# A change to a kernel

A Trainium2 kernel in raw Bass. Each change is traced through the code before it is run; then its result is given, and at the end why.

## The inputs

From the reference program:

~~~python
kernel_name = 'mk_macaron_d1_jaxref_r8_b28879'
_drawn_inputs = setup_inputs
def setup_inputs(seed: int=0):
    np.random.seed(seed)
    _w = jnp.asarray
    def _L0_attn_setup():
        import jax, jax.numpy as jnp
        import numpy as np
        D_MODEL = 256
        D_HEAD = 128
        N_HEADS = 16
        D_LATENT = 64
        B = 2
        S = 256
        key = jax.random.key(seed)
        ks = jax.random.split(key, 6)
        sc = 0.02
        return {'x': jax.random.normal(ks[0], (B, S, D_MODEL), jnp.float32), 'W_down': jax.random.normal(ks[1], (D_LATENT, D_MODEL), jnp.float32) * sc, 'W_uk': jax.random.normal(ks[2], (N_HEADS * D_HEAD, D_LATENT), jnp.float32) * sc, 'W_uv': jax.random.normal(ks[3], (N_HEADS * D_HEAD, D_LATENT), jnp.float32) * sc, 'W_q': jax.random.normal(ks[4], (N_HEADS * D_HEAD, D_MODEL), jnp.float32) * sc, 'W_o': jax.random.normal(ks[5], (D_MODEL, N_HEADS * D_HEAD), jnp.float32) * sc}
    _L0_attn_in = _L0_attn_setup()
    def _L0_ffn_setup():
        import jax, jax.numpy as jnp
        import numpy as np
        import math
        NUM_EXPERTS = 12
        TOP_K = 2
        CAP_FACTOR = 1.25
        key = jax.random.key(seed)
        k0, k1, k2, k3, k4 = jax.random.split(key, 5)
        B, S, H, F = (4, 512, 256, 32)
        hidden_states = jax.random.normal(k0, (B, S, H), jnp.float32)
        gate_w = jax.random.normal(k1, (NUM_EXPERTS, H), jnp.float32) * 0.02
        w1 = jax.random.normal(k2, (NUM_EXPERTS, F, H), jnp.float32) * 0.02
        w2 = jax.random.normal(k3, (NUM_EXPERTS, H, F), jnp.float32) * 0.02
        w3 = jax.random.normal(k4, (NUM_EXPERTS, F, H), jnp.float32) * 0.02
        return dict(hidden_states=hidden_states, gate_w=gate_w, w1=w1, w2=w2, w3=w3)
    _L0_ffn_in = _L0_ffn_setup()
    _d = {'L0_attn_x': _L0_attn_in['x'], 'L0_attn_W_down': _L0_attn_in['W_down'], 'L0_attn_W_uk': _L0_attn_in['W_uk'], 'L0_attn_W_uv': _L0_attn_in['W_uv'], 'L0_attn_W_q': _L0_attn_in['W_q'], 'L0_attn_W_o': _L0_attn_in['W_o'], 'L0_ffn_gate_w': _L0_ffn_in['gate_w'], 'L0_ffn_w1': _L0_ffn_in['w1'], 'L0_ffn_w2': _L0_ffn_in['w2'], 'L0_ffn_w3': _L0_ffn_in['w3']}
    _x0 = _d['L0_attn_x']
    _d['L0_attn_x'] = jax.random.normal(jax.random.fold_in(jax.random.key(seed), 1), (2, 512, 256), dtype=_x0.dtype)
    del _x0
    return _d
def setup_inputs(seed=0):
    import zlib
    import numpy as np
    out = dict(_drawn_inputs(seed))
    spreads = {}
    factors = {'L0_attn_W_down': 7.206,
     'L0_attn_W_uk': 8.0,
     'L0_attn_W_uv': 6.324,
     'L0_attn_W_q': 8.0,
     'L0_attn_W_o': 6.436,
     'L0_ffn_gate_w': 8.0,
     'L0_ffn_w1': 8.0,
     'L0_ffn_w2': 8.0,
     'L0_ffn_w3': 8.0}
    for name, (base, spread) in spreads.items():
        noise = np.random.default_rng([zlib.crc32(name.encode()), seed]).standard_normal(out[name].shape)
        drawn = base * np.exp(spread * noise) if base else spread * noise
        out[name] = jnp.asarray(drawn.astype(out[name].dtype))
    for name, factor in factors.items():
        out[name] = (out[name] * factor).astype(out[name].dtype)
    return out
~~~

## The kernel

This version passes the check below. Parts that the changes do not touch are left out, as marked.

~~~python
import concourse.bass as bass
from concourse import mybir
from contextlib import ExitStack
def bass_macaron_moe_mla_moe(
    nc: bass.Bass,
    x_in: bass.AP,
    W_down: bass.AP,
    W_uk: bass.AP,
    W_uv: bass.AP,
    W_q: bass.AP,
    W_o: bass.AP,
    gate_w: bass.AP,
    w1: bass.AP,
    w2: bass.AP,
    w3: bass.AP,
    out: bass.AP,
):
    F32 = mybir.dt.float32
    BF16 = mybir.dt.bfloat16
    FP16 = mybir.dt.float16
    I32 = mybir.dt.int32
    ALU = mybir.AluOpType
    ACT = mybir.ActivationFunctionType
    AX = mybir.AxisListType
    P = 128
    B, SEQ, D = x_in.shape
    T = B * SEQ
    NB = T // P
    SB = SEQ // P
    DC = D // P
    HALF = T // 2
    HB = HALF // P
    E, F, _ = w1.shape
    EF = E * F
    FC = EF // P
    EPC = P // F
    CAP = -(-T * 5 // (E * 4))
    LAT = W_down.shape[0]
    H = W_uk.shape[0] // P
    NP = H // 2
    SCALE = 1.0 / float(P) ** 0.5
    EPS = 1e-5
    HUGE = 1.5e38
    FAR = 3.4e38
    HEAD_UNITS = [[(0, 2, 0), (0, 0, 3 * P)], [(0, 3, 0)], [(0, 1, 0), (1, 1, 2 * P)],
                  [(1, 2, 0), (1, 0, 3 * P)], [(1, 3, 0)]]
    HU = len(HEAD_UNITS)
    UNITS = 2 * HU
    LAST_UNIT = [2, 4]
    SCORE_BANK = [0, 1, 7, 2, 0, 1, 2, 0, 1, 7]
    HELD_BY = [-3, -2, -1, -4, 0, 1, 3, 4, 5, None]
    Y_BANK = [0, 1, 2, 3, 4, 6, 0, 1]
    XT_BANK = [[6, 7], [4, 7]]
    M_BANK = [4, 5, 4, 5]
    N_BANK = [7, 6, 5, 3]
    LAT_BANK = [2, 1]
    FIRST_QUERY_BANK = [4, 0]
    OUT_BANK = [2, 0, 1, 7, 3, 2, 5, 4]
    x_d = x_in.rearrange("b s d -> (b s) d").rearrange("(n p) d -> p n d", p=P)
    out_d = out.rearrange("b s d -> (b s) d").rearrange("(n p) d -> p n d", p=P)
    ctx = ExitStack()
    with ctx:
        def sb(name, shape, dt):
            return ctx.enter_context(nc.sbuf_tensor(name, shape, dt))
        def sem(name):
            return ctx.enter_context(nc.semaphore(name))
        ident = sb("ident", [P, P], F32)
        identb = sb("identb", [P, P], BF16)
        tri = sb("tri", [P, P], BF16)
        onesb = sb("onesb", [P, P], BF16)
        maskneg = sb("maskneg", [P, SB * P], BF16)
        rank_i = sb("rank_i", [P, NB, E], I32)
        rank = sb("rank", [P, NB, E], F32)
        sel = sb("sel", [P, FC, P], BF16)
        X = sb("X", [P, NB, D], F32)
        xn = sb("xn", [P, NB, D], F32)
        xT = sb("xT", [P, DC, HALF], F32)
        xT_hi = sb("xT_hi", [P, DC, T], FP16)
        xT_lo = sb("xT_lo", [P, DC, T], FP16)
        st = sb("st", [P, NB, 6], F32)
        mv = sb("mv", [P, NB, 2], F32)
# ... lines 82 to 90 left out
        def within_cT(size, dt):
            at = taken[0]
            taken[0] += size * (2 if dt == F32 else 1)
            assert taken[0] <= NP * 2 * NB * P
            piece = cT_flat[:, at:taken[0]]
            return piece.bitcast(F32) if dt == F32 else piece
        hT_hi = within_cT(FC * T, BF16).rearrange("p (j t) -> p j t", j=FC)
        hT_lo = within_cT(FC * T, BF16).rearrange("p (j t) -> p j t", j=FC)
# ... lines 99 to 137 left out
        c_lo = ffn_buf[:, :, :].rearrange("p a n -> p (a n)").bitcast(BF16).rearrange("p (i n c) -> p i n c", i=NP, n=NB)
        Mq = [sb("Mq_hi", [P, DC, H, LAT], BF16), sb("Mq_lo", [P, DC, H, LAT], BF16)]
        Nv = [sb("Nv_hi", [P, NP, D], BF16), sb("Nv_lo", [P, NP, D], BF16)]
        latT_hi = sb("latT_hi", [P, T], BF16)
# ... lines 142 to 152 left out
        bank = [ctx.enter_context(nc.psum_tensor(f"bank{i}", [P, 512], F32)) for i in range(8)]
# ... lines 154 to 200 left out
        n_lo = sem("n_lo")
# ... lines 202 to 205 left out
        u_ps = sem("u_ps")
        u_taken = sem("u_taken")
        u_hi = sem("u_hi")
        u_lo = sem("u_lo")
# ... lines 210 to 212 left out
        prob_ready = sem("prob_ready")
# ... lines 214 to 224 left out
        cT_early = sem("cT_early")
# ... lines 226 to 231 left out
        def weight_splits():
            for n, wT in enumerate((w1T, w3T)):
                for c in range(DC):
                    yield bank[2 * n + c][:, 0:EF], [t[:, c, :] for t in wT]
            yield bank[4][:, 0:2 * D], [t[:, 0:2, :].rearrange("p j d -> p (j d)") for t in w2T]
            yield bank[5][:, 0:D], [t[:, 2, :] for t in w2T]
            src = bank[5][:, D:D + DC * LAT].rearrange("p (c l) -> p c l", c=DC)
            yield src.unsqueeze(2).to_broadcast([P, DC, 2, LAT]), [t[:, :, :, :] for t in wdT]
        N_W = 2 * DC + 3
        GATE_AT = D + DC * LAT
        def turned_lat(part):
            return bank[6][:, :].bitcast(BF16).rearrange("p (n r l) -> p n r l", n=NB, r=2)[:, :, part, :]
        def tokens(t):
            return slice(t * HALF, (t + 1) * HALF)
        def blk(n):
            return slice(n * P, (n + 1) * P)
        def beyond(i, j):
            return isinstance(i, int) and i * UNITS + j >= NP * UNITS
        @block.sync
        def _(sp):
# ... lines 252 to 267 left out
            def transpose_context(i, first, until, done):
                for part, c in enumerate((c_hi, c_lo)):
                    sp.dma_start_transpose(cT[:, i, part, first:until, :],
                                           c[:, i, first:until, :].rearrange("p n c -> p (n c)")).then_inc(done, 16)
            for i in range(NP):
                for t in range(2):
                    for part, ready in enumerate((u_hi, u_lo)):
                        sp.wait_ge(ready, i * 2 + (t + 1))
                        for side in range(2):
                            sp.dma_start(uc[LAT * part:LAT * (part + 1), i * 2 + side:i * 2 + side + 1, tokens(t)],
                                         stage[LAT * side:LAT * (side + 1), part:part + 1, tokens(t)]).then_inc(u_moved[t], 16)
                if i >= 2:
                    sp.wait_ge(clo_ready, B + 2 * B * (i - 1))
# ... lines 281 to 292 left out
        def _(pool):
# ... lines 294 to 318 left out
            def wo_low(c, part):
                pool.wait_ge(wo_hi, 2 * c + part // 2 + 1)
                cols = slice(part * (H * P // 4), (part + 1) * (H * P // 4))
                nc.gpsimd.tensor_tensor(wo_hl[1][:, c, cols], wo[:, c, cols], wo_hl[0][:, c, cols], ALU.subtract).then_inc(wo_lo, 1)
# ... lines 323 to 364 left out
            def divide_context(i, side):
                for b in range(B):
                    of_head = slice(LAT * side, LAT * (side + 1))
                    pool.wait_ge(rsum_ready, i * (2 * B) + (side * B + b + 1))
                    pool.wait_ge(ctx_free, i * (2 * B) + (side * B + B + b + 1))
                    nc.gpsimd.tensor_tensor(cst[:, b, :, :], craw[:, b, :, 0:LAT],
                                            rsum[:, b, :].unsqueeze(2).to_broadcast([P, SB, LAT]), ALU.mult).then_inc(cst_ready, 1)
                    pool.wait_ge(cst_ready, i * (2 * B) + (side * B + b + 1))
                    hi, lo = (c[:, bass.ds(i, 1), SB * b:SB * (b + 1), of_head].rearrange("p i n l -> p (i n) l") for c in (c_hi, c_lo))
                    nc.gpsimd.tensor_copy(hi, cst[:, b, :, :]).then_inc(chi_ready, 1)
                    pool.wait_ge(chi_ready, i * (2 * B) + (side * B + b + 1))
                    nc.gpsimd.tensor_tensor(lo, cst[:, b, :, :], hi, ALU.subtract).then_inc(clo_ready, 1)
            def split_second_queries(i):
                pool.wait_ge(u_moved[1], i * 64)
                pool.wait_ge(u_taken, i)
                nc.gpsimd.tensor_copy(stage[:, 0, tokens(1)], u_raw[:, :]).then_inc(u_hi, 1)
                pool.wait_ge(u_hi, i * 2 + 2)
                nc.gpsimd.tensor_tensor(stage[:, 1, tokens(1)], u_raw[:, :], stage[:, 0, tokens(1)], ALU.subtract).then_inc(u_lo, 1)
            for i in range(NP - 1):
                split_second_queries(i + 1)
# ... lines 385 to 389 left out
        def _(act):
            act.dma_start(X[:, HB // 2:HB, :], x_d[:, HB // 2:HB, :]).then_inc(ld["x0"], 16)
            act.dma_start(w1n[:, :, :], w1.rearrange("e f d -> (e f) d").rearrange("(j p) d -> p j d", p=P)).then_inc(ld["w1"], 16)
            act.dma_start(X[:, HB:NB, :], x_d[:, HB:NB, :]).then_inc(ld["x1"], 16)
            def layernorm_std(i, t):
                act.wait_ge(var_ready[i], t + 1)
                half = slice(t * HB, (t + 1) * HB)
                nc.scalar.activation(std[:, half], ve[:, half], ACT.Sqrt).then_inc(std_ready[i], 1)
            def wo_high(c, half):
                act.wait_ge(ld[f"wo{c}"], 16)
                cols = slice(half * (H * P // 2), (half + 1) * (H * P // 2))
                nc.scalar.copy(wo_hl[0][:, c, cols], wo[:, c, cols]).then_inc(wo_hi, 1)
            def split_xT(L, t):
                for c in range(DC):
                    act.wait_ge(xT_ps[2 * L], DC * t + c + 1)
                    nc.scalar.copy(xT_hi[:, c, tokens(t)], bank[XT_BANK[t][c]][:, :]).then_inc(xThi_ready[2 * L], 1)
                if t == 0:
                    for c in range(DC):
                        nc.scalar.copy(xT[:, c, :], bank[XT_BANK[0][c]][:, :]).then_inc(xT_32[L], 1)
            def ffn(L):
                def copy_h1(s):
                    act.wait_ge(h_ps[L], s + 1)
                    if s >= 2:
                        act.wait_ge(z_ready[L], s - 1)
                    nc.scalar.copy(h1c[:, s % 2, :], bank[2 * (s % 2)][:, :]).then_inc(h1_ready[L], 1)
                def silu(s):
                    t, j = divmod(s, FC)
                    act.wait_ge(z_ready[L], s + 1)
                    nc.scalar.activation(g[:, j, tokens(t)], g[:, j, tokens(t)], ACT.Silu).then_inc(silu_ready[L], 1)
                def split_h(s):
                    t, j = divmod(s, FC)
                    act.wait_ge(hw_ready[L], s + 1)
                    nc.scalar.copy(hT_hi[:, j, tokens(t)], g[:, j, tokens(t)]).then_inc(hThi_ready[L], 1)
                copy_h1(0)
                if L == 0:
# ... lines 425 to 429 left out
                if L == 0:
                    wo_high(0, 1)
                act.wait_ge(dlt_ready[L], 1)
                nc.scalar.activation(share[:, 0, :], dlt[:, :], ACT.Tanh, scale=-0.5)
                nc.scalar.activation(share[:, 1, :], dlt[:, :], ACT.Tanh, scale=0.5).then_inc(share_ready[L], 1)
# ... lines 435 to 453 left out
            for k, (src, dst) in enumerate(weight_splits()):
                act.wait_ge(w_ps, N_W if k >= N_W - 2 else k + 1)
                nc.scalar.copy(dst[0], src).then_inc(w_hi, 1)
                if k == 2 * DC - 1:
                    split_xT(0, 0)
                    layernorm_std(0, 1)
            ffn(0)
            act.wait_ge(ld["wuv"], 16)
            nc.scalar.copy(wuv_hl[0][:, :, :], wuv[:, :, :]).then_inc(wuv_hi, 1)
            layernorm_std(1, 0)
            def split_fold(k):
                act.wait_ge(m_ps, k + 1)
                hg, c = divmod(k, DC)
                nc.scalar.activation(Mq[0][:, c, 8 * hg:8 * hg + 8, :].rearrange("p h l -> p (h l)"), bank[M_BANK[k]][:, :],
                                     ACT.Copy, scale=SCALE).then_inc(m_hi, 1)
            def split_tokens(k):
                t, c = divmod(k, DC)
                act.wait_ge(xT_ps[1], k + 1)
                nc.scalar.copy(xT_hi[:, c, tokens(t)], bank[k][:, :]).then_inc(xThi_ready[1], 1)
            def split_W_q(half):
                heads = slice(H // 4 * half, H // 4 * (half + 1))
                nc.scalar.copy(wq_hl[0][:, heads, :], wq[:, H // 2:H, :][:, heads, :]).then_inc(wq_hi, 1)
            split_fold(0)
            layernorm_std(1, 1)
            nc.scalar.activation(warm[:, :], ident[:, 0:1], ACT.Exp)
            act.wait_ge(woT_ready, 16 * 2 * DC)
            act.wait_ge(ld["wq"], 16)
            split_fold(1)
            for k in range(DC):
                split_tokens(k)
            split_W_q(0)
            def split_N(k):
                act.wait_ge(n_ps, k + 1)
                nc.scalar.copy(Nv[0][:, 2 * k:2 * k + 2, :].rearrange("p h d -> p (h d)"), bank[N_BANK[k]][:, :]).then_inc(n_hi, 1)
            def take_queries(i):
                act.wait_ge(u_lo, i * 2)
                act.wait_ge(u_ps, i * 2 + 2)
                nc.scalar.copy(u_raw[:, :], bank[7][:, :]).then_inc(u_taken, 1)
            def split_queries(i, t):
                if not isinstance(i, int):
                    act.wait_ge(u_moved[t], i * 64)
                act.wait_ge(u_ps, i * 2 + (t + 1))
                nc.scalar.copy(stage[:, 0, tokens(t)], bank[FIRST_QUERY_BANK[t] if isinstance(i, int) and i == 0 else 7][:, :]).then_inc(u_hi, 1)
            def exponent(i, j):
                u = j % UNITS
                act.wait_ge(max_ready, i * UNITS + (j + 1))
                for n, (b, q, at) in enumerate(HEAD_UNITS[u % HU]):
                    cols = slice(at, at + P * (q + 1))
                    last = nc.scalar.activation(prob[:, u % 2, cols], bank[SCORE_BANK[u]][:, cols], ACT.Exp,
                                                bias=nmax[:, u, n:n + 1], scale=-1.0)
                last.then_inc(prob_ready, 1)
            def split(i, j):
                act.wait_ge(pT_ps, i * UNITS + (j + 1))
                nc.scalar.copy(pT_hi[:, j % 2, :], bank[3 + j % 2][:, :]).then_inc(pThi_ready, 1)
            def attention_step(i, j, queries=True):
                if not beyond(i, j + 3):
                    exponent(i, j + 3)
                if queries and j == 1:
                    split_queries(i + 1, 0)
                if queries and j == 3:
                    take_queries(i + 1)
                if not beyond(i, j + 2):
                    split(i, j + 2)
            def split_latents(t):
                act.wait_ge(lat_ps, t + 1)
                nc.scalar.copy(latT_hi[:, tokens(t)], bank[LAT_BANK[t]][:, :]).then_inc(lat_hi, 1)
            split_N(0)
            for k in range(DC, 2 * DC):
                split_tokens(k)
            split_N(1)
            split_W_q(1)
            act.wait_ge(ld["wuk"], 16)
            nc.scalar.copy(wuk_hl[0], wuk[:, H // 2:H, :]).then_inc(wq_hi, 1)
            split_N(2)
            split_queries(0, 0)
            split_latents(0)
            split_queries(0, 1)
            split_latents(1)
            split_N(3)
            split_fold(2)
            exponent(0, 0)
            exponent(0, 1)
            split_fold(3)
            split(0, 0)
            exponent(0, 2)
            split(0, 1)
            attention_step(0, 0)
            with act.Fori(0, NP - 1) as i:
                for j in range(1, UNITS + 1):
                    attention_step(i, j)
            for j in range(1, UNITS - 2):
                attention_step(NP - 1, j, queries=False)
            def split_last_context(b):
                act.wait_ge(ctx_free, (H - 1) * B + B + b + 1)
                nc.scalar.copy(c_hi[:, NP - 1, SB * b:SB * (b + 1), LAT:2 * LAT], cst[:, b, :, :]).then_inc(chi_last, 1)
            split_last_context(0)
            split_last_context(1)
            layernorm_std(2, 0)
            split_xT(1, 0)
            layernorm_std(2, 1)
            ffn(1)
        @block.vector
        def _(dve):
            steps = [0]
            def link(ins):
                steps[0] += 1
                ins.then_inc(dve_step, 1)
                dve.wait_ge(dve_step, steps[0])
            def variances(i, t):
                half = range(HB * t, HB * (t + 1))
                if i == 0:
                    dve.wait_ge(ld[f"x{t}"], 16 * (2 - t))
                for n in half:
                    nc.vector.bn_stats(st[:, n, :], X[:, n, :]).then_inc(st_ready, 1)
                aggregate(i, t)
            def statistics(k, n, waited):
                dve.wait_ge(x_added[k], waited)
                nc.vector.bn_stats(st[:, bass.ds(n, 1), :].rearrange("p a s -> p (a s)"),
                                   X[:, bass.ds(n, 1), :].rearrange("p a d -> p (a d)")).then_inc(st_ready, 1)
            def aggregate(i, t):
                half = range(HB * t, HB * (t + 1))
                dve.wait_ge(st_ready, NB * i + HB * (t + 1))
                for n in half:
                    last = nc.vector.bn_aggr(mv[:, n, :], st[:, n, :])
                link(last)
                nc.vector.tensor_scalar_add(ve[:, HB * t:HB * (t + 1)], mv[:, HB * t:HB * (t + 1), 1], EPS).then_inc(var_ready[i], 1)
            def normalise_tokens(i, t):
                dve.wait_ge(std_ready[i], t + 1)
                link(nc.vector.reciprocal(rstd[:, HB * t:HB * (t + 1)], std[:, HB * t:HB * (t + 1)]))
                for n in range(HB * t, HB * (t + 1)):
                    nc.vector.tensor_scalar(xn[:, n, :], X[:, n, :], mv[:, n, 0:1], rstd[:, n:n + 1],
                                            ALU.subtract, ALU.mult).then_inc(xn_ready[i], 1)
            def split_xT(L):
                for c in range(DC):
                    dve.wait_ge(xThi_ready[2 * L], DC + c + 1)
                    nc.vector.tensor_tensor(xT_lo[:, c, tokens(1)], bank[XT_BANK[1][c]][:, :], xT_hi[:, c, tokens(1)],
                                            ALU.subtract).then_inc(xTlo_ready[2 * L], 1)
            def split_weights(ks):
                for k, (src, dst) in enumerate(weight_splits()):
                    if k in ks:
                        dve.wait_ge(w_hi, N_W if k >= N_W - 2 else k + 1)
                        nc.vector.tensor_tensor(dst[1], src, dst[0], ALU.subtract).then_inc(w_lo, 1)
            def over_experts(v):
                return v.unsqueeze(2).to_broadcast([P, NB, E])
            def choose(L, src, k):
                link(nc.vector.reduce_max(top[:, k, :], src, AX.X))
                link(nc.vector.tensor_tensor(eq[:, :, :], src, over_experts(top[:, k, :]), ALU.is_equal))
                link(nc.vector.tensor_tensor(tb[:, :, :], eq[:, :, :], rank[:, :, :], ALU.mult))
                link(nc.vector.reduce_max(tr[:, k, :], tb[:, :, :], AX.X))
                nc.vector.tensor_tensor(chosen[:, k, :, :], tb[:, :, :], over_experts(tr[:, k, :]),
                                        ALU.is_equal).then_inc(chosen_ready[L], 1)
                dve.wait_ge(chosen_ready[L], k + 1)
            def ffn(L):
                def product(s):
                    t, j = divmod(s, FC)
                    dve.wait_ge(h1_ready[L], s + 1)
                    nc.vector.tensor_tensor(g[:, j, tokens(t)], h1c[:, s % 2, :], bank[2 * (s % 2) + 1][:, :],
                                            ALU.mult).then_inc(z_ready[L], 1)
                def weigh(s):
                    t, j = divmod(s, FC)
                    dve.wait_ge(wexp_ps[L], s + 1)
                    dve.wait_ge(silu_ready[L], s + 1)
                    nc.vector.tensor_tensor(g[:, j, tokens(t)], g[:, j, tokens(t)], bank[5 + 2 * (s % 2)][:, :],
                                            ALU.mult).then_inc(hw_ready[L], 1)
                def split_h(s):
                    t, j = divmod(s, FC)
                    dve.wait_ge(hThi_ready[L], s + 1)
                    nc.vector.tensor_tensor(hT_lo[:, j, tokens(t)], g[:, j, tokens(t)], hT_hi[:, j, tokens(t)],
                                            ALU.subtract).then_inc(hTlo_dve[L], 1)
                product(0)
# ... lines 624 to 686 left out
            def split_fold(k):
                dve.wait_ge(m_hi, k + 1)
                hg, c = divmod(k, DC)
                hi, lo = (m[:, c, 8 * hg:8 * hg + 8, :].rearrange("p h l -> p (h l)") for m in Mq)
                nc.vector.scalar_tensor_tensor(out=lo, in0=bank[M_BANK[k]][:, :], scalar=SCALE, in1=hi,
                                               op0=ALU.mult, op1=ALU.subtract).then_inc(m_lo, 1)
            def split_tokens(k):
                t, c = divmod(k, DC)
                dve.wait_ge(xThi_ready[1], k + 1)
                nc.vector.tensor_tensor(xT_lo[:, c, tokens(t)], bank[k][:, :], xT_hi[:, c, tokens(t)],
                                        ALU.subtract).then_inc(xTlo_ready[1], 1)
            for k in range(2):
# ... lines 699 to 701 left out
            def split_N(k):
                dve.wait_ge(n_hi, k + 1)
                hi, lo = (m[:, 2 * k:2 * k + 2, :].rearrange("p h d -> p (h d)") for m in Nv)
                nc.vector.tensor_tensor(lo, bank[N_BANK[k]][:, :], hi, ALU.subtract).then_inc(n_lo, 1)
            def split_queries(i, t):
                dve.wait_ge(u_hi, i * 2 + (t + 1))
                nc.vector.tensor_tensor(stage[:, 1, tokens(t)], bank[FIRST_QUERY_BANK[t] if isinstance(i, int) and i == 0 else 7][:, :], stage[:, 0, tokens(t)],
                                        ALU.subtract).then_inc(u_lo, 1)
            def row_max(i, j):
                u = j % UNITS
                dve.wait_ge(const_step, 2)
                dve.wait_ge(s_ps, i * UNITS + (j + 1))
                parts = HEAD_UNITS[u % HU]
                src = bank[SCORE_BANK[u]]
                for n, (b, q, at) in enumerate(parts):
                    last = nc.vector.tensor_tensor_reduce(
                        out=src[:, at:at + P * (q + 1)], in0=src[:, at:at + P * (q + 1)], in1=maskneg[:, SEQ - P * (q + 1):SEQ],
                        scale=-1.0, scalar=FAR, op0=ALU.add, op1=ALU.min, accum_out=nmax[:, u, n:n + 1])
                last.then_inc(max_ready, 1)
            def split(i, j):
                dve.wait_ge(pThi_ready, i * UNITS + (j + 1))
                nc.vector.tensor_tensor(pT_lo[:, j % 2, :], bank[3 + j % 2][:, :], pT_hi[:, j % 2, :],
                                        ALU.subtract).then_inc(pTlo_ready, 1)
            def take_context(i, side, b):
                src = bank[5 + b][:, 0:SB * (LAT + 1)].rearrange("p (q l) -> p q l", q=SB)
                dve.wait_ge(clo_ready, i * (2 * B) + (side * B + 1 + b))
                dve.wait_ge(ctx_ps, i * (2 * B) + (side * B + b + 1))
                nc.vector.tensor_copy(craw[:, b, :, :], src).then_inc(ctx_free, 1)
            def invert_sums(i, side):
                dve.wait_ge(ctx_free, i * (2 * B) + (side * B + 2 * B))
                nc.vector.reciprocal(rsum[:, :, :], craw[:, :, :, LAT]).then_inc(rsum_ready, B)
            def normalise_last(b):
                src = bank[5 + b][:, 0:SB * (LAT + 1)].rearrange("p (q l) -> p q l", q=SB)
                dve.wait_ge(clo_ready, (H - 1) * B + 1 + b)
                dve.wait_ge(ctx_ps, (H - 1) * B + b + 1)
                nc.vector.reciprocal(rsum[:, b, :], src[:, :, LAT]).then_inc(rsum_ready, 1)
                dve.wait_ge(rsum_ready, (H - 1) * B + b + 1)
                nc.vector.tensor_tensor(cst[:, b, :, :], src[:, :, 0:LAT],
                                        rsum[:, b, :].unsqueeze(2).to_broadcast([P, SB, LAT]), ALU.mult).then_inc(ctx_free, 1)
            def attention_step(i, j, queries=True):
                side, unit = divmod(j - 1, HU)
                if j and unit in LAST_UNIT:
                    take_context(i, side, LAST_UNIT.index(unit))
                if not beyond(i, j + 1):
                    split(i, j + 1)
                if not beyond(i, j + 4):
                    row_max(i, j + 4)
                if queries and j == 1:
                    split_queries(i + 1, 0)
                if j and unit == LAST_UNIT[-1]:
                    invert_sums(i, side)
            def split_latents(t):
                dve.wait_ge(lat_hi, t + 1)
                nc.vector.tensor_tensor(latT_lo[:, tokens(t)], bank[LAT_BANK[t]][:, :], latT_hi[:, tokens(t)],
                                        ALU.subtract).then_inc(lat_lo, 1)
            for k in range(2):
                split_N(k)
            split_queries(0, 0)
            split_N(2)
            split_latents(0)
            split_queries(0, 1)
            split_latents(1)
            split_N(3)
            split_fold(2)
            row_max(0, 0)
            row_max(0, 1)
            dve.wait_ge(lat_ps, 3)
            for part in range(2):
                last = nc.vector.tensor_copy(lat[:, :, part * (LAT + 1):part * (LAT + 1) + LAT], turned_lat(part))
            last.then_inc(lat_ready, 1)
            split_fold(3)
            row_max(0, 2)
            split(0, 0)
            row_max(0, 3)
            attention_step(0, 0)
            for i in range(NP - 1):
                for j in range(1, UNITS + 1):
                    attention_step(i, j)
            for j in range(1, UNITS - 2):
                attention_step(NP - 1, j, queries=False)
            def split_last_context(b):
                dve.wait_ge(chi_last, b + 1)
                hi, lo = (c[:, NP - 1, SB * b:SB * (b + 1), LAT:2 * LAT] for c in (c_hi, c_lo))
                nc.vector.tensor_tensor(lo, cst[:, b, :, :], hi, ALU.subtract).then_inc(clo_last, 1)
            def add_attention(n):
                dve.wait_ge(attn_ps, n + 1)
                nc.vector.tensor_tensor(X[:, n, :], X[:, n, :], bank[OUT_BANK[n]][:, 0:D], ALU.add).then_inc(x_added[1], 1)
            normalise_last(0)
            split(NP - 1, UNITS - 1)
            split_last_context(0)
            normalise_last(1)
            split_last_context(1)
            for n in range(NB):
                add_attention(n)
                statistics(1, n, n + 1)
# ... lines 797 to 805 left out
        def _(pe):
            mm = nc.tensor.matmul
            def split_product(dst, left, right, K, start=True, stop=True):
                terms = [(0, 0, k) for k in range(K)] + [(0, 1, k) for k in range(K)] + [(1, 0, k) for k in range(K)]
                for n, (a, b, k) in enumerate(terms):
                    last = mm(dst, left(k)[a], right(k)[b], start=start and n == 0, stop=stop and n == len(terms) - 1)
                return last
            def transpose_xn(i, t, banks):
                pe.wait_ge(xn_ready[i], HB * (t + 1))
                for c in range(DC):
                    for n in range(HB):
                        last = nc.tensor.transpose(bank[banks[c]][:, blk(n)], xn[:, HB * t + n, blk(c)], ident[:, :])
                    last.then_inc(xT_ps[i], 1)
# ... lines 819 to 833 left out
            def ffn(L):
                HIDDEN = [(0, n, w, k) for n in range(2) for w in range(2) for k in range(DC)]
                HI = len(HIDDEN)
                HIDDEN += [(1, n, 0, k) for n in range(2) for k in range(DC)]
                def hidden(s, first=0, until=len(HIDDEN)):
                    t, j = divmod(s, FC)
                    for m in range(first, until):
                        part, n, w, k = HIDDEN[m]
                        if m == 0:
                            pe.wait_ge(xThi_ready[2 * L], DC * (t + 1))
                            if s >= 2:
                                pe.wait_ge(z_ready[L], s - 1)
                        if L == 0 and s == 0 and m < HI and k == 0:
                            if (n, w) == (0, 0):
                                pe.wait_ge(w_lo, DC)
                            if n == 1:
                                pe.wait_ge((w_hi, w_lo)[w], 2 * DC)
                        if m == HI:
                            pe.wait_ge(xTlo_ready[2 * L], DC * (t + 1))
                        last = mm(bank[2 * (s % 2) + n][:, :], (w1T, w3T)[n][w][:, k, blk(j)],
                                  (xT_hi, xT_lo)[part][:, k, tokens(t)],
                                  start=(part == 0 and w == 0 and k == 0), stop=(part == 1 and k == DC - 1))
                    if until == len(HIDDEN):
                        last.then_inc(h_ps[L], 1)
                def spread(s):
                    t, j = divmod(s, FC)
                    if s >= 2:
                        pe.wait_ge(hw_ready[L], s - 1)
                    mm(bank[5 + 2 * (s % 2)][:, :], sel[:, j, :], wgtT[:, tokens(t)], start=True, stop=True).then_inc(wexp_ps[L], 1)
                def logits(n):
                    if n % HB == 0:
# ... lines 865 to 877 left out
                def second_half():
                    if L == 0:
                        pe.wait_ge(w_lo, 2 * DC + 1)
                    else:
                        pe.wait_ge(x_added[1], NB)
                    pe.wait_ge(xT_32[L], DC)
                    transpose_xn(2 * L, 1, XT_BANK[1])
                FIRST, SECOND = (slice(k * NB * E, (k + 1) * NB * E) for k in range(2))
                def rank_within(k, start, stop):
                    pe.wait_ge(chosen_ready[L], k + 1)
                    dst = bank[5][:, (FIRST, SECOND)[k]]
                    picks = chosen[:, k, :, :].rearrange("p n e -> p (n e)")
                    mm(dst, tri[:, :], picks, start=start, stop=False)
                    for n in range(1, NB):
                        last = mm(dst[:, n * E:NB * E], onesb[:, :], picks[:, 0:(NB - n) * E], start=False, stop=stop and n == NB - 1)
                    return last
                def positions_of_first():
                    pe.wait_ge(chosen_ready[L], 1)
                    blank = wgt_hl[:, 0:3, P // 2:P]
                    mm(bank[5][:, 0:2 * NB * E].rearrange("p (n c) -> p n c", n=3), tri[:, :], blank, start=True, stop=False)
                    rank_within(0, False, False)
                    for n in range(NB):
                        mm(bank[5][:, SECOND].rearrange("p (n e) -> p n e", n=NB), onesb[:, :],
                           chosen[:, 0, n, :].unsqueeze(1).to_broadcast([P, NB, E]), start=False, stop=False)
                def positions():
                    rank_within(1, False, True).then_inc(pos_ps[L], 1)
                def transpose_weights():
                    pe.wait_ge(wgt_ready[L], 1)
                    for n in range(NB):
                        last = nc.tensor.transpose(bank[6][:, :].bitcast(BF16)[:, blk(n)], wgt_hl[:, n, :], identb[:, :])
                    last.then_inc(wgtT_ps[L], 1)
# ... lines 909 to 933 left out
                for n in range(NB):
# ... lines 935 to 942 left out
                    for part, wparts in ((0, (0, 1)), (1, (0,))):
# ... lines 944 to 946 left out
                        for w in wparts:
                            for k in range(FC):
                                last = mm(bank[Y_BANK[n]][:, 0:D], (hT_hi, hT_lo)[part][:, k, blk(n)], w2T[w][:, k, :],
                                          start=(part == 0 and w == 0 and k == 0), stop=(part == 1 and k == FC - 1))
                    last.then_inc(y_ps[L], 1)
            pe.wait_ge(ones_ready, 1)
            for _ in range(12):
                mm(bank[7][:, :], onesb[:, :], onesb[:, :].unsqueeze(1).to_broadcast([P, 512 // P, P]), start=True, stop=True)
            pe.wait_ge(const_step, 2)
            for n, (wn, key) in enumerate(((w1n, "w1"), (w3n, "w3"))):
# ... lines 957 to 965 left out
            def fold_W_q(k):
                hg, c = divmod(k, DC)
                if hg == 0 and M_BANK[k] in Y_BANK:
                    pe.wait_ge(x_added[0], Y_BANK.index(M_BANK[k]) + 1)
                for h in range(8):
                    dst = bank[M_BANK[k]][:, LAT * h:LAT * (h + 1)]
                    if hg == 0:
                        last = mm(dst, wq[:, h, blk(c)], wuk[:, h, :], start=True, stop=True)
                    else:
                        last = split_product(dst, lambda _: [w[:, h, blk(c)] for w in wq_hl], lambda _: [w[:, h, :] for w in wuk_hl], 1)
                last.then_inc(m_ps, 1)
            for k in range(2):
                fold_W_q(k)
            pe.wait_ge(x_added[0], NB)
            def fold_W_o(k):
                for h in range(4):
                    side = h % 2
                    last = split_product(bank[N_BANK[k]][LAT * side:LAT * (side + 1), D * (h // 2):D * (h // 2 + 1)],
                                         lambda _: [w[:, 4 * k + h, :] for w in wuv_hl],
                                         lambda _: [w[:, 4 * k + h, :] for w in woT], 1)
                last.then_inc(n_ps, 1)
            def queries(i, t):
                first = isinstance(i, int) and i == 0
                if not first:
                    pe.wait_ge(u_lo, i * 2 + t)
                split_product(bank[FIRST_QUERY_BANK[t] if first else 7][:, :],
                              lambda k: [m[:, k, bass.ds(i * 2, 2), :].rearrange("p h l -> p (h l)") for m in Mq],
                              lambda k: [xT_hi[:, k, tokens(t)], xT_lo[:, k, tokens(t)]], DC).then_inc(u_ps, 1)
            def scores(i, j):
                u = j % UNITS
                first_use = {0: 0, 2: 1}
                if u in first_use:
                    pe.wait_ge(u_moved[first_use[u]], i * 64 + 64 * (j // UNITS + 1))
                if HELD_BY[u] is None:
                    if not (isinstance(i, int) and i == NP - 1):
                        pe.wait_ge(u_taken, i + 1)
                else:
                    held = HELD_BY[u] + j - u
                    if not (isinstance(i, int) and i * UNITS + held < 0):
                        pe.wait_ge(prob_ready, i * UNITS + (held + 1))
                dst = bank[SCORE_BANK[u]]
                for n, (b, q, at) in enumerate(HEAD_UNITS[u % HU]):
                    cols = slice(at, at + P * (q + 1))
                    keys = slice(SEQ * b, SEQ * b + P * (q + 1))
                    queries_of = uc[:, i * 2 + j // HU, SEQ * b + P * q:SEQ * b + P * (q + 1)]
                    mm(dst[:, cols], queries_of, latT_hi[:, keys], start=True, stop=False)
                    last = mm(dst[:, cols], queries_of, latT_lo[:, keys], start=False, stop=True)
                last.then_inc(s_ps, 1)
            def transposes(i, j):
                pe.wait_ge(prob_ready, i * UNITS + (j + 1))
                if not (isinstance(i, int) and i == 0 and j < 2):
                    pe.wait_ge(pTlo_ready, i * UNITS + (j - 1))
                for k in range(SB):
                    last = nc.tensor.transpose(bank[3 + j % 2][:, blk(k)], prob[:, j % 2, blk(k)], ident[:, :])
                last.then_inc(pT_ps, 1)
            def context(i, j):
                unit = j % HU
                if unit == 0 or unit == 2:
                    pe.wait_ge(ctx_free, i * (2 * B) + (j // HU * B + unit // 2 + 1))
                pe.wait_ge(pTlo_ready, i * UNITS + (j + 1))
                for b, q, at in HEAD_UNITS[unit]:
                    dst = bank[5 + b][:, q * (LAT + 1):(q + 1) * (LAT + 1)]
                    for k in range(q + 1):
                        n = SB * b + k
                        p_hi, p_lo = (p[:, j % 2, at + P * k:at + P * (k + 1)] for p in (pT_hi, pT_lo))
                        mm(dst, p_hi, lat[:, n, 0:LAT + 1], start=(k == 0), stop=False)
                        mm(dst[:, 0:LAT], p_hi, lat[:, n, LAT + 1:2 * LAT + 1], start=False, stop=False)
                        last = mm(dst, p_lo, lat[:, n, 0:LAT + 1], start=False, stop=(k == q))
                if unit in LAST_UNIT:
                    last.then_inc(ctx_ps, 1)
            def attention_step(i, j, with_queries=True):
                if with_queries and j in (1, 3):
                    queries(i + 1, j // 2)
                if not beyond(i, j + 4):
                    scores(i, j + 4)
                context(i, j)
                if not beyond(i, j + 2):
                    transposes(i, j + 2)
            pe.wait_ge(wuv_lo, 1)
            pe.wait_ge(woT_ready, 16 * 2 * DC)
            def latents(t):
                split_product(bank[LAT_BANK[t]][:, :],
                              lambda k: [w[:, k, :, :].rearrange("p r l -> p (r l)") for w in wdT],
                              lambda k: [xT_hi[:, k, tokens(t)], xT_lo[:, k, tokens(t)]], DC).then_inc(lat_ps, 1)
            fold_W_o(0)
            transpose_xn(1, 0, [0, 1])
            fold_W_o(1)
            transpose_xn(1, 1, [2, 3])
            pe.wait_ge(m_lo, 2)
            fold_W_o(2)
            pe.wait_ge(xTlo_ready[1], DC)
            queries(0, 0)
            pe.wait_ge(xTlo_ready[1], 2 * DC)
            latents(0)
            queries(0, 1)
            latents(1)
            fold_W_o(3)
            pe.wait_ge(wq_lo, 1)
            pe.wait_ge(u_lo, 1)
            fold_W_q(2)
            pe.wait_ge(n_lo, 2)
            pe.wait_ge(lat_lo, 2)
            for n in range(NB):
                for part, latT in enumerate((latT_hi, latT_lo)):
                    last = nc.tensor.transpose(turned_lat(part)[:, n, :], latT[0:LAT, blk(n)], identb[0:LAT, 0:LAT])
            last.then_inc(lat_ps, 1)
            pe.wait_ge(u_lo, 2)
            for j in range(2):
                scores(0, j)
            pe.wait_ge(n_lo, 3)
            fold_W_q(3)
            pe.wait_ge(n_lo, 4)
            transposes(0, 0)
            scores(0, 2)
            pe.wait_ge(m_lo, 3)
            transposes(0, 1)
            scores(0, 3)
            pe.wait_ge(lat_ready, 1)
            pe.wait_ge(m_lo, 4)
            attention_step(0, 0)
            with pe.Fori(0, NP - 1) as i:
                for j in range(1, UNITS + 1):
                    attention_step(i, j)
            TERMS = [(0, 0), (0, 1), (1, 0)]
            def project(n, first, until):
                for i in range(first, until):
                    for part, w in TERMS:
                        last = mm(bank[OUT_BANK[n]][:, 0:D], cT[:, i, part, n, :], Nv[w][:, i, :],
                                  start=(i == 0 and (part, w) == TERMS[0]), stop=(i == NP - 1 and (part, w) == TERMS[-1]))
                if until == NP:
                    last.then_inc(attn_ps, 1)
            ahead = {UNITS - 4: (0, 2), UNITS - 3: (2, 3), UNITS - 2: (3, 4), UNITS - 1: (4, NP - 2)}
            for j in range(1, UNITS):
                if j == min(ahead):
                    pe.wait_ge(cT_early, 16 * 2 * (NP - 2))
                if j in ahead:
                    project(0, *ahead[j])
                attention_step(NP - 1, j, with_queries=False)
            for n in range(1, HB):
                project(n, 0, NP - 2)
            pe.wait_ge(cT_mid, 16 * 2)
            pe.wait_ge(cT_last[0], 16 * 2)
            for n in range(HB):
                project(n, NP - 2, NP)
            pe.wait_ge(cT_last[1], 16 * 2)
            for n in range(HB, NB):
                if n == NB - 1:
                    transpose_xn(2, 0, XT_BANK[0])
                if n == HB + 1:
                    pe.wait_ge(x_added[1], 1)
                project(n, 0, NP)
            pe.wait_ge(x_added[1], NB - 1)
            ffn(1)
_INS = ['L0_attn_x', 'L0_attn_W_down', 'L0_attn_W_uk', 'L0_attn_W_uv', 'L0_attn_W_q', 'L0_attn_W_o',
        'L0_ffn_gate_w', 'L0_ffn_w1', 'L0_ffn_w2', 'L0_ffn_w3']
_OUTS = [((2, 512, 256), 'float32')]
def kernel(**inputs):
    import numpy as _np
    import concourse.bacc as _bacc
    from concourse import mybir as _mybir
    from concourse.bass_utils import run_bass_kernel_spmd as _run
    nc = _bacc.Bacc("TRN2", target_bir_lowering=False, num_devices=1)
    arrays, args = {}, []
    for name in _INS:
        a = _np.ascontiguousarray(inputs[name])
        arrays[f"in_{name}_dram"] = a
        args.append(nc.dram_tensor(f"in_{name}_dram", a.shape, _mybir.dt.from_np(a.dtype), kind="ExternalInput").ap())
    for i, (shape, dtype) in enumerate(_OUTS):
        dt = _mybir.dt.from_np(_np.dtype(dtype))
        args.append(nc.dram_tensor(f"out_{i}_dram", shape, dt, kind="ExternalOutput").ap())
# ... lines 1136 to 1140 left out
~~~

## The check

Each version is built for the chip and then run in the instruction-level simulator with its race detector on. The run must end, and the outputs must be finite and agree with the reference within bounds. A version can fail by a data race, a semaphore race, a deadlock, NaN or inf, wrong values, a read of memory that it has not written, or a refusal by the build. The simulator fills memory that was never written with NaN and refuses most reads of bytes that still belong to an earlier tile. The race detector takes semaphore waits and drains, with what follows from them, as order. Queue order serves between TensorE's matmuls and transposes, except in the row-tile case below; on another engine it does not order a compute instruction's write after an earlier compute instruction's read, whatever the distance. It also counts as data races, when nothing orders them, two engines on one PSUM bank and 32-partition quadrant, reads included; two matmuls from different row tiles of one tiling mode into one bank and quadrant; and two Pool instructions in which different Q7 cores both read or both write the same 16 partitions, the cores being counted from each operand's start partition. A wait on an engine's compute instruction covers its earlier compute instructions. Most reads of SBUF or PSUM bytes last written under another tensor's name are refused, padding included.

## Change 1, to the kernel above

~~~diff
--- before.py
+++ after.py
@@ -47,8 +47,9 @@
     HU = len(HEAD_UNITS)
     UNITS = 2 * HU
     LAST_UNIT = [2, 4]
-    SCORE_BANK = [0, 1, 7, 2, 0, 1, 2, 0, 1, 7]
-    HELD_BY = [-3, -2, -1, -4, 0, 1, 3, 4, 5, None]
+    SCORE_BANK = [0, 1, 2, 0, 1, 2, 0, 1, 2, 7]
+    HELD_BY = [-4, -3, -2, 0, 1, 2, 3, 4, 5, None]
+    QUERY_STEPS = [[7, 8, 9], [1, 2, 3]]
     Y_BANK = [0, 1, 2, 3, 4, 6, 0, 1]
     XT_BANK = [[6, 7], [4, 7]]
     M_BANK = [4, 5, 4, 5]
@@ -490,7 +491,7 @@
                 act.wait_ge(u_ps, i * 2 + 2)
                 nc.scalar.copy(u_raw[:, :], bank[7][:, :]).then_inc(u_taken, 1)
             def split_queries(i, t):
-                if not isinstance(i, int):
+                if not (isinstance(i, int) and i == 0):
                     act.wait_ge(u_moved[t], i * 64)
                 act.wait_ge(u_ps, i * 2 + (t + 1))
                 nc.scalar.copy(stage[:, 0, tokens(t)], bank[FIRST_QUERY_BANK[t] if isinstance(i, int) and i == 0 else 7][:, :]).then_inc(u_hi, 1)
@@ -505,12 +506,12 @@
             def split(i, j):
                 act.wait_ge(pT_ps, i * UNITS + (j + 1))
                 nc.scalar.copy(pT_hi[:, j % 2, :], bank[3 + j % 2][:, :]).then_inc(pThi_ready, 1)
-            def attention_step(i, j, queries=True):
+            def attention_step(i, j, queries=True, following=True):
                 if not beyond(i, j + 3):
                     exponent(i, j + 3)
-                if queries and j == 1:
-                    split_queries(i + 1, 0)
-                if queries and j == 3:
+                if following and j == QUERY_STEPS[0][-1]:
+                    split_queries(i + 2, 0)
+                if queries and j == QUERY_STEPS[1][-1]:
                     take_queries(i + 1)
                 if not beyond(i, j + 2):
                     split(i, j + 2)
@@ -537,12 +538,15 @@
             split(0, 0)
             exponent(0, 2)
             split(0, 1)
+            split_queries(1, 0)
             attention_step(0, 0)
-            with act.Fori(0, NP - 1) as i:
+            with act.Fori(0, NP - 2) as i:
                 for j in range(1, UNITS + 1):
                     attention_step(i, j)
+            for j in range(1, UNITS + 1):
+                attention_step(NP - 2, j, following=False)
             for j in range(1, UNITS - 2):
-                attention_step(NP - 1, j, queries=False)
+                attention_step(NP - 1, j, queries=False, following=False)
             def split_last_context(b):
                 act.wait_ge(ctx_free, (H - 1) * B + B + b + 1)
                 nc.scalar.copy(c_hi[:, NP - 1, SB * b:SB * (b + 1), LAT:2 * LAT], cst[:, b, :, :]).then_inc(chi_last, 1)
@@ -738,7 +742,7 @@
                 dve.wait_ge(rsum_ready, (H - 1) * B + b + 1)
                 nc.vector.tensor_tensor(cst[:, b, :, :], src[:, :, 0:LAT],
                                         rsum[:, b, :].unsqueeze(2).to_broadcast([P, SB, LAT]), ALU.mult).then_inc(ctx_free, 1)
-            def attention_step(i, j, queries=True):
+            def attention_step(i, j, queries=True, following=True):
                 side, unit = divmod(j - 1, HU)
                 if j and unit in LAST_UNIT:
                     take_context(i, side, LAST_UNIT.index(unit))
@@ -746,8 +750,8 @@
                     split(i, j + 1)
                 if not beyond(i, j + 4):
                     row_max(i, j + 4)
-                if queries and j == 1:
-                    split_queries(i + 1, 0)
+                if following and j == QUERY_STEPS[0][-1]:
+                    split_queries(i + 2, 0)
                 if j and unit == LAST_UNIT[-1]:
                     invert_sums(i, side)
             def split_latents(t):
@@ -773,12 +777,13 @@
             row_max(0, 2)
             split(0, 0)
             row_max(0, 3)
+            split_queries(1, 0)
             attention_step(0, 0)
             for i in range(NP - 1):
                 for j in range(1, UNITS + 1):
-                    attention_step(i, j)
+                    attention_step(i, j, following=i + 2 < NP)
             for j in range(1, UNITS - 2):
-                attention_step(NP - 1, j, queries=False)
+                attention_step(NP - 1, j, queries=False, following=False)
             def split_last_context(b):
                 dve.wait_ge(chi_last, b + 1)
                 hi, lo = (c[:, NP - 1, SB * b:SB * (b + 1), LAT:2 * LAT] for c in (c_hi, c_lo))
@@ -987,10 +992,21 @@
             def queries(i, t):
                 first = isinstance(i, int) and i == 0
                 if not first:
-                    pe.wait_ge(u_lo, i * 2 + t)
+                    pe.wait_ge(n_lo, 4)
                 split_product(bank[FIRST_QUERY_BANK[t] if first else 7][:, :],
                               lambda k: [m[:, k, bass.ds(i * 2, 2), :].rearrange("p h l -> p (h l)") for m in Mq],
                               lambda k: [xT_hi[:, k, tokens(t)], xT_lo[:, k, tokens(t)]], DC).then_inc(u_ps, 1)
+            def query_piece(i, t, piece):
+                if t:
+                    pe.wait_ge(u_lo, i * 2 + 1)
+                elif piece == 0:
+                    pe.wait_ge(prob_ready, (i - 1) * UNITS)
+                m, x = ((0, 0), (0, 1), (1, 0))[piece]
+                for k in range(DC):
+                    last = mm(bank[7][:, :], Mq[m][:, k, bass.ds(i * 2, 2), :].rearrange("p h l -> p (h l)"),
+                              (xT_hi, xT_lo)[x][:, k, tokens(t)], start=(piece == 0 and k == 0), stop=(piece == 2 and k == DC - 1))
+                if piece == 2:
+                    last.then_inc(u_ps, 1)
             def scores(i, j):
                 u = j % UNITS
                 first_use = {0: 0, 2: 1}
@@ -1033,11 +1049,13 @@
                         last = mm(dst, p_lo, lat[:, n, 0:LAT + 1], start=False, stop=(k == q))
                 if unit in LAST_UNIT:
                     last.then_inc(ctx_ps, 1)
-            def attention_step(i, j, with_queries=True):
-                if with_queries and j in (1, 3):
-                    queries(i + 1, j // 2)
+            def attention_step(i, j, with_queries=True, following=True):
                 if not beyond(i, j + 4):
                     scores(i, j + 4)
+                if following and j in QUERY_STEPS[0]:
+                    query_piece(i + 2, 0, QUERY_STEPS[0].index(j))
+                if with_queries and j in QUERY_STEPS[1]:
+                    query_piece(i + 1, 1, QUERY_STEPS[1].index(j))
                 context(i, j)
                 if not beyond(i, j + 2):
                     transposes(i, j + 2)
@@ -1082,10 +1100,13 @@
             scores(0, 3)
             pe.wait_ge(lat_ready, 1)
             pe.wait_ge(m_lo, 4)
+            queries(1, 0)
             attention_step(0, 0)
-            with pe.Fori(0, NP - 1) as i:
+            with pe.Fori(0, NP - 2) as i:
                 for j in range(1, UNITS + 1):
                     attention_step(i, j)
+            for j in range(1, UNITS + 1):
+                attention_step(NP - 2, j, following=False)
             TERMS = [(0, 0), (0, 1), (1, 0)]
             def project(n, first, until):
                 for i in range(first, until):
@@ -1100,7 +1121,7 @@
                     pe.wait_ge(cT_early, 16 * 2 * (NP - 2))
                 if j in ahead:
                     project(0, *ahead[j])
-                attention_step(NP - 1, j, with_queries=False)
+                attention_step(NP - 1, j, with_queries=False, following=False)
             for n in range(1, HB):
                 project(n, 0, NP - 2)
             pe.wait_ge(cT_mid, 16 * 2)
~~~

### Trace

1. Hunks, in order.
- Constants: `SCORE_BANK` goes to banks 0,1,2 in rotation with unit 9 in bank 7; `HELD_BY` is renumbered; `QUERY_STEPS` is new.
- ACT `split_queries`: the `u_moved` wait is now skipped only for pair 0.
- ACT `attention_step`: pair i+2 first half is split at step 9, not pair i+1 at step 1. `take_queries(i+1)` stays at step 3.
- ACT driver: `split_queries(1, 0)` is added, `Fori` ends at NP-2, and period 6 is static.
- DVE: the same move of `split_queries`.
- PE: `queries` waits `n_lo`; `query_piece` is new on bank 7 (`u_lo`, `prob_ready`, `u_ps`); the steps are reordered, `queries(1, 0)` is added, and period 6 is static.
- The last period passes `following=False`.

2. Sizes: B=2, SEQ=512, T=1024, NB=8, SB=4, DC=2, H=16, NP=8, UNITS=10, HU=5. New unit to bank map: 0→0, 1→1, 2→2, 3→0, 4→1, 5→2, 6→0, 7→1, 8→2, 9→7.

3. Does `HELD_BY` name the previous user inside the score rotation? u0 in bank 0 follows unit 6 of the last period, -4. u1 follows 7, -3. u2 follows 8, -2. u3 to u8 follow 0 to 5. All match. For period 0, u3 waits `prob_ready` 1, since `i * UNITS + held` is 0 and not negative. `exponent(0, 0)` is issued on ACT before anything that needs `scores(0, 3)`, so that wait can be met.

4. Is bank 2 free for the first `scores(0, 2)`? Earlier users are `transpose_xn(1, 1, [2, 3])`, closed by the wait `xTlo_ready[1]` 4, and `latents(0)` (`LAT_BANK` 2), closed by `pe.wait_ge(lat_lo, 2)`. Both come earlier in PE order. Free.

5. `u_ps` counts: (0,0)=1, (0,1)=2, `queries(1, 0)`=3, (1,1) at period 0 step 3 =4, (2,0) at step 9 =5, (2,1)=6. The last is (7,1)=16 at period 6 step 3. Readers wait 2i+t+1, which agrees. PE and ACT `Fori(0, 6)` give i+2 up to 7, and DVE uses `i + 2 < NP`, the same set.

6. Bank 7 in a middle trip, i=3. Steps 1–3 write (4,1) after `u_lo` 9, the DVE split of (4,0). ACT takes it at its step 3. `scores(3, 9)` at PE step 5 waits `u_taken` 4. Step 7 writes (5,0) after `prob_ready` 40, which is the exponent of unit (3,9) and follows its row_max. Between pieces, scores go to units 11, 12, 13 (banks 1, 2, 0) and 5, 6, 7 (banks 2, 0, 1), so no other `start` clears bank 7's bits. Ordered.

7. Could `u_hi` or `u_lo` of (i+2,0) overtake Pool's of (i+1,1)? PE step 8 issues `scores(i, 12)`, which waits `u_moved[1] >= (i+2)*64`. That needs all four DMAs of (i+1,1), the last two of which sync sends only after both its counters. Piece 2 at step 9 comes after it, and ACT's copy waits on that `u_ps`. No overtaking. `stage` for t=0 is guarded by `u_moved[0] >= (i+2)*64` before ACT writes, and DVE inherits that through `u_hi`.

8. Startup blocking: PE reaches `queries(1, 0)` after `lat_ready` 1, `m_lo` 4 and `n_lo` 4. DVE gives these without waiting on `u_ps` 3. ACT `split_queries(1, 0)` needs `u_moved[0]` 64, which depends on `u_hi` 1 and `u_lo` 1. Bank 7's `split_N(0)` is covered by `n_lo` 4. No cycle. At step 9, PE needs `prob_ready` for unit 10 from ACT step 7, and piece 2 precedes `context` and `transposes`, so ACT's wait is met.

9. `scores(7, 9)` has no wait of its own, since i is NP-1. The previous bank 7 user is unit (6,9), whose exponent is `prob_ready` 70. `scores(7, 8)` on the same queue waited 76. Covered.

10. Which code outside the attention loop relied on the old map? `OUT_BANK = [2, 0, 1, 7, ...]`, and the last period runs `project(0, *ahead[j])` from j=6: `mm(bank[OUT_BANK[n]][:, 0:D], ...)`, bank 2 with `start` true. In the old map bank 2's last unit was 6. In the new map it is unit 8, so does PE know that unit 8 was consumed by then?

11. Period 7 on PE: step 4 issues `scores(7, 8)` into bank 2. Step 5 issues `scores(7, 9)` with no wait, `context(7, 5)` with `pTlo_ready` 76 and `ctx_free` 31, and `transposes(7, 7)` with `prob_ready` 78 and `pTlo_ready` 76. Then j=6 waits `cT_early` 192 and issues `project(0, 0, 2)` before `attention_step(7, 6)`.
Consumers of unit 8 are DVE `row_max(7, 8)` at its step 4, which reads and writes bank 2 and makes `max_ready` 79, and ACT `exponent(7, 8)` at step 5, which reads bank 2 and makes `prob_ready` 79.

12. Does any wait reach 79? `prob_ready` 78 is unit 7, whose exponent waited `max_ready` 78 only. `pTlo_ready` 76 is DVE's `split(7, 5)`, issued in step 4 before `row_max(7, 8)`. `ctx_free` 31 is `take_context(7, 0, 0)` at DVE step 3. `cT_early` 192 is six pairs of two transposes, pairs 0 to 5. Sync issues pair 5's in its i=7 trip after `clo_ready` 26, the divided contexts of pair 5. None depends on unit (7,8). `transposes(7, 8)` with `prob_ready` 79 comes only in step 6, after the project. Under the old map the same point needed 77 and had 78.

13. So PE writes columns 0 to 255 of bank 2, all four quadrants, unordered with DVE's read and write and with ACT's read. The Trainium skill's page on PSUM says that any two engines on one bank and quadrant collide and that `start` overwrites the data. The remaining OUT_BANK users 0, 1 and 7 come after `transposes(7, 9)` waited 80, so those hold.

14. Weighing: queries, semaphores, startup and period 6 close. The bank 2 conflict between `project(0, 0, 2)` and unit (7,8) has no ordering on any schedule, so the detector should report it. Wrong values could follow but would be met later. The forecast is a data race.

Verdict before the run: it fails with a data race (chance of passing: 4 in 100).

### Result

The version failed with a data race.

~~~text
PsumBankConflict: PSUM bank conflict (core 0): PE WRITE(bank2) and the earlier DVE WRITE(bank2) both use PSUM bank 2, partitions 0-31, and nothing orders them: the earlier instruction is DVE instruction #507 and engine PE is only synchronized with DVE instructions through #504.
Prior Instruction I-1735 : DVE TENSOR_TENSOR_REDUCE_ADD_MIN out=[dt.float32@bank2_set+384:[[512, 128], [1, 128]], dt.float32@nmax_set+17:[[20, 128], [1, 1]]] in=[dt.float32@bank2_set+384:[[512, 128], [1, 128]], dt.bfloat16@maskneg_set+384:[[512, 128], [1, 128]], 340000000000000000000000000000000000000, -1] isa_opcode=174 verify=True op_name=TENSOR_TENSOR_REDUCE_ADD_MIN rd1_en=True subdim=0 shape=CustomDveShape.TTSS imm2=0.0 row=1 perf_max=0 stateful=False 
Current Instruction I-3315 :  PE Matmult wait:S[cT_early]>=192 out=[dt.float32@bank2_set:[[512, 128], [1, 256]]] in=[dt.bfloat16@Nv_hi_set:[[2048, 128], [1, 256]], dt.bfloat16@cT_set:[[16384, 128], [1, 128]]] start_tensor_calc=True stop_tensor_calc=False tile_size=(128, 128) tile_position=(0, 0) 
~~~

## Trying a fix

Steps 10 to 12 of the trace found it: I-3315 is `project(0, 0, 2)` behind `cT_early` 192, and I-1735 writes `nmax` slot 17, the unit (7,8) reduction. Swapping banks 2 and 0 in `OUT_BANK`, entry 5 included, meets unit (7,6), already covered by `prob_ready` 78.

~~~diff
--- before.py
+++ after.py
@@ -57,5 +57,5 @@
     LAT_BANK = [2, 1]
     FIRST_QUERY_BANK = [4, 0]
-    OUT_BANK = [2, 0, 1, 7, 3, 2, 5, 4]
+    OUT_BANK = [0, 2, 1, 7, 3, 0, 5, 4]
     x_d = x_in.rearrange("b s d -> (b s) d").rearrange("(n p) d -> p n d", p=P)
     out_d = out.rearrange("b s d -> (b s) d").rearrange("(n p) d -> p n d", p=P)
~~~

Bank 0 last holds unit (7,6), consumed at `prob_ready` 77; `transposes(7, 7)` already waited 78. `project(1, ...)` enters bank 2 after `transposes(7, 9)` waited 80. Entry 5 reuses bank 0, which `x_added[1]` 1 frees; `ffn(1)` waits seven additions. No wait is added, so no new cycle arises. The risks are left-out lines that rely on the old banks and a query fault that the first conflict hid. Chance of passing: 88 in 100.

The patched version passed the check.

The run confirms that the swap in `OUT_BANK` clears the bank 2 conflict and that no query fault lay hidden behind it in the simulator; the patched version was not run on a chip. It cures the fault by moving the write, adds no wait and gives up no part of the change. Keeping the old banks and waiting for `prob_ready` 79 before `project(0, 0, 2)` is another place to mend, which no run here tries. Entry 5 was not tested alone.

## Why change 1 failed

The deciding rule, in the check and on the Trainium skill's page on PSUM, is that two engines may not use one bank and quadrant unordered, even at different columns. Before the change, the wait that PE already held for a later unit also covered the last score unit in block 0's projection bank.

A chip would be harmed if the accesses overlap: the page gives `PSUM_COLLISION` and wrong data. Even without an overlap, a projection that lands before unit (7,8) is last read overwrites its score columns 0 to 255.

The trace in hindsight. The forecast was right. Steps 10 to 12 decided it, and they hold. Step 6 wrongly places units 5 and 11 between query pieces: `scores` comes before `query_piece` in a step, so both are issued before the first piece, and the step's conclusion stands. Step 12's "Sync issues pair 5's in its i=7 trip" rests partly on left-out lines; the printed wait `cT_early` 192 and the message carry the case without it. The result settles the bank 2 doubt. The pass of the patched version, with only `OUT_BANK` changed, supports the closings of steps 3 to 9 in the simulator.

To carry over. When a rotation of PSUM banks is renumbered, recompute the last user of each bank and compare it with the highest wait held where other code, here the projection through `OUT_BANK`, first takes that bank.
